# A change to a kernel

A Trainium2 kernel in raw Bass for eight cores. Each change is traced through the code before it is run; then its result is given, and at the end why.

## The inputs

From the reference program:

~~~python
kernel_name = 'mk_adaln_d1_jaxref_r4_1bcd97'
_drawn_inputs = setup_inputs
def setup_inputs(seed: int=0):
    np.random.seed(seed)
    _w = jnp.asarray
    def _L0_attn_setup():
        import jax, jax.numpy as jnp
        import numpy as np
        B, T, K, H = (2, 512, 256, 16)
        key = jax.random.key(seed)
        ks = jax.random.split(key, 9)
        sc = 0.02
        return {'x': jax.random.normal(ks[0], (B, T, K), dtype=jnp.float32), 'Wq_w': jax.random.normal(ks[1], (K, K), dtype=jnp.float32) * sc, 'Wq_b': jax.random.normal(ks[2], (K,), dtype=jnp.float32) * sc, 'Wk_w': jax.random.normal(ks[3], (K, K), dtype=jnp.float32) * sc, 'Wk_b': jax.random.normal(ks[4], (K,), dtype=jnp.float32) * sc, 'Wv_w': jax.random.normal(ks[5], (K, K), dtype=jnp.float32) * sc, 'Wv_b': jax.random.normal(ks[6], (K,), dtype=jnp.float32) * sc, 'Wo_w': jax.random.normal(ks[7], (K, K), dtype=jnp.float32) * sc, 'Wo_b': jax.random.normal(ks[8], (K,), dtype=jnp.float32) * sc}
    _L0_attn_in = _L0_attn_setup()
    def _L0_ffn_setup():
        import jax, jax.numpy as jnp
        import numpy as np
        E = 8
        K = 2
        D = 256
        B, N = (4, 1024)
        DC = 128
        key = jax.random.key(seed)
        ks = jax.random.split(key, 6)
        x = jax.random.normal(ks[0], (B, N, D), jnp.float32)
        cond = jax.random.normal(ks[1], (B, N, DC), jnp.float32)
        mask = jnp.ones((B, N), jnp.float32)
        W_shared = jax.random.normal(ks[2], (D, D), jnp.float32) * 0.02
        W_expert = jax.random.normal(ks[3], (D, D), jnp.float32) * 0.02
        W_gate = jax.random.normal(ks[4], (D, E - 1), jnp.float32) * 0.02
        bias = jnp.zeros((D,), jnp.float32)
        return dict(x=x, cond=cond, mask=mask, W_shared=W_shared, W_expert=W_expert, W_gate=W_gate, bias=bias)
    _L0_ffn_in = _L0_ffn_setup()
    _L0_c = _w((lambda *s: np.random.randn(*s).astype(np.float32) * 0.05)(4, 256))
    _L0_wmod = _w((lambda *s: np.random.randn(*s).astype(np.float32) * 0.05)(256, 6 * 256) * 256 ** (-0.5))
    _d = {'L0_attn_x': _L0_attn_in['x'], 'L0_attn_Wq_w': _L0_attn_in['Wq_w'], 'L0_attn_Wq_b': _L0_attn_in['Wq_b'], 'L0_attn_Wk_w': _L0_attn_in['Wk_w'], 'L0_attn_Wk_b': _L0_attn_in['Wk_b'], 'L0_attn_Wv_w': _L0_attn_in['Wv_w'], 'L0_attn_Wv_b': _L0_attn_in['Wv_b'], 'L0_attn_Wo_w': _L0_attn_in['Wo_w'], 'L0_attn_Wo_b': _L0_attn_in['Wo_b'], 'L0_ffn_cond': _L0_ffn_in['cond'], 'L0_ffn_mask': _L0_ffn_in['mask'], 'L0_ffn_W_shared': _L0_ffn_in['W_shared'], 'L0_ffn_W_expert': _L0_ffn_in['W_expert'], 'L0_ffn_W_gate': _L0_ffn_in['W_gate'], 'L0_ffn_bias': _L0_ffn_in['bias'], 'L0_c': _L0_c, 'L0_wmod': _L0_wmod}
    _x0 = _d['L0_attn_x']
    _d['L0_attn_x'] = jax.random.normal(jax.random.fold_in(jax.random.key(seed), 1), (4, 1024, 256), dtype=_x0.dtype)
    del _x0
    return _d
def setup_inputs(seed=0):
    import zlib
    import numpy as np
    out = dict(_drawn_inputs(seed))
    spreads = {'L0_ffn_bias': (0.0, 0.31)}
    factors = {'L0_attn_Wq_w': 8.0,
     'L0_attn_Wq_b': 8.0,
     'L0_attn_Wk_w': 8.0,
     'L0_attn_Wk_b': 8.0,
     'L0_attn_Wv_w': 8.0,
     'L0_attn_Wv_b': 8.0,
     'L0_attn_Wo_w': 8.0,
     'L0_attn_Wo_b': 8.0,
     'L0_ffn_W_gate': 8.0}
    for name, (base, spread) in spreads.items():
        noise = np.random.default_rng([zlib.crc32(name.encode()), seed]).standard_normal(out[name].shape)
        drawn = base * np.exp(spread * noise) if base else spread * noise
        out[name] = jnp.asarray(drawn.astype(out[name].dtype))
    for name, factor in factors.items():
        out[name] = (out[name] * factor).astype(out[name].dtype)
    return out
~~~

## The kernel

This version passes the check below. Parts that the changes do not touch are left out, as marked.

~~~python
from contextlib import ExitStack
import concourse.bass as bass
from concourse import mybir
from concourse.alu_op_type import AluOpType as ALU
ACT = mybir.ActivationFunctionType
AX = mybir.AxisListType
F32 = mybir.dt.float32
BF16 = mybir.dt.bfloat16
P = 128
CORES = 8
B, T, D = 4, 1024, 256
SHARE = CORES // B
OWN = T // SHARE
H, DH = 16, 16
KT = D // P
NJ = T // P
XN = 2
OT = P // SHARE
NI = OWN // P
NC = 2
CJ, CI = NJ // NC, NI // NC
CK, CQ = T // NC, OWN // NC
BANK = 512
HG = 4
NG = H // HG
GROUPS = NC * NG
HT = H // KT
E_GATE = 7
LN_EPS = 1e-5
GATE_FLOOR = 0.25
SCORE_SCALE = 1.0 / D ** 0.5
MASKED = -1.0e38
NPARTS = 3
Q_PARTS = (1, 2, 0, 0, 0, 1)
K_PARTS = (0, 0, 0, 1, 2, 1)
ROWS = DH * len(Q_PARTS)
M_ROW = ROWS
MROWS = HG * NPARTS
K_ROW = M_ROW + MROWS
ALL_ROWS = K_ROW + 1
TAIL = ALL_ROWS - ROWS
MOD_SA, MOD_CA, MOD_GA, MOD_SB, MOD_CB, MOD_GB = range(6)
def key_blocks():
    tiles = [[] for _ in range(NC)]
    for i in range(NI):
        seen = (i + 1) * 2 * P
        for piece, key0 in enumerate(range(0, seen, BANK)):
            keys = min(BANK, seen - key0)
            heads = BANK // keys
            tiles[i // CI] += [(i, piece, h, heads, key0, keys) for h in range(0, HG, heads)]
    return tiles
MAX_TILES = key_blocks()
PIECES = 1 + max(x[1] for c in MAX_TILES for x in c)
UNITS = [(c, t, j, max(0, OT * j - CQ * c), CQ - max(0, OT * j - CQ * c), j >= CJ * c)
         for c in range(NC) for t in range(NG) for j in range(CJ * (c + 1))]
NU = len(UNITS)
FIRST_UNIT = {g: next(u for u, x in enumerate(UNITS) if NG * x[0] + x[1] == g) for g in range(GROUPS)}
LAST_UNIT = {g: max(u for u, x in enumerate(UNITS) if NG * x[0] + x[1] == g) for g in range(GROUPS)}
NP_BUF = 4
FILL = (34, 5, 1, 3, 8, 1, 1, 12)
M_STEPS = 5
FROM_ACT = ((0, 1, 0),)
QK_ORDER = (("k", 0), ("q", 0), ("k", 1), ("q", 1))
def group(c, t):
    return NG * c + t
def masked_before(u):
    return sum(x[5] for x in UNITS[:u + 1])
ORDER = """
fill 0, silu, heads_rows, k_tails 0, k_tails 1, k_tails 2, stats 0, norm 0 0, rstd 0 0, store 0 0 0,
    q_tails 0, modc 0, k_tails 3, h 0 0, h 0 1, drop_key, spread, part 0 0 1, part 0 0 2, store 0 0 1, store 0 0 2,
    store 0 1 0, part 0 1 1, store 0 1 1, store 0 1 2, fill 1,
    fill 2, part 0 1 2, part 0 2 1, stats 1, qk 0 0, rstd 0 1, qk 0 1, qk 0 2, part 0 2 2,
    norm 0 1, store 0 2 0, qk 0 3, store 0 3 0, store 0 2 1, part 0 3 1, store 0 2 2, gbc, v 0 0,
    v 0 1, modc 1, h 1 0, h 1 1, part 0 3 2, store 0 3 1, score 0 0 0, score 0 1 0, score 0 0 1, qk 1 0, v 1 0,
    store 0 3 2, late, store 1 0 0, store 1 0 1, qk 1 1, score 0 0 2, score 0 0 3, score 0 1 1,
    score 0 0 4, store 1 0 2, store 1 1 0, score 0 0 5, score 0 1 2, split 0 0 0, store 1 1 1, part 1 0 1, qk 1 2,
    part 1 0 2, part 1 1 1, qk 1 3, store 1 1 2, m 0 0, split 0 0 1, store 1 3 0, split 0 0 2, part 1 1 2,
# ... lines 78 to 111 left out
attend 29, on 1 0, weigh 26, weigh 27, score 1 3 2, m 1 2, weigh 28,
attend 30, score 1 3 3, wo 0 0, on 0 1,
attend 31, rstd 1 0, weigh 29, score 1 3 4, on 1 1, score 1 3 5, weigh 30, weigh 31, score 1 3 6, score 1 3 7,
    norm 1 0,
attend 32, wo 1 0, wo 0 1, stats2 0, aggr2 0, wo 1 1, score 1 3 8,
attend 33,
attend 34, bias 0, score 1 3 9, stats2 1, score 1 3 10, weigh 32, score 1 3 11,
attend 35, rstd 1 1, weigh 33, weigh 34, h2 0 0, h2 0 1, aggr2 1, norm 1 1,
attend 36, score 1 3 12, score 1 3 13, split 1 3 0,
attend 37, split 1 3 1, gate 0, split 1 3 2, split 1 3 3, gsoft 0, weigh 35,
# ... lines 122 to 130 left out
attend 47, weigh 43, out 0, weigh 44, weigh 45, weigh 46, weigh 47, out 1, on 2 0, finish 1, on 3 0, turn 1 2,
    turn 1 3, rows 2, on 2 1, on 3 1, stats2 2, aggr2 2, rows 3, rstd 1 2, stats2 3, wo 2 1, aggr2 3, norm 1 2,
    norm 1 3, wo 3 1, fill 3, fill 4, fill 5, fill 6, h2 2 0, h2 2 1, h2 3 0, gsoft 2, gsoft 3, h2 3 1, gate 2,
    ffn 2 0, bias 2, bias 3, gate 3, ffn 2 1, ffn 3 0, ffn 3 1, base 2, gtop 2 3, base 3, rstd 1 3, finish 2, out 2,
    fill 7, finish 3, out 3
"""
PLAN = [tuple(int(x) if x.isdigit() else x for x in step.split()) for step in ORDER.replace("\n", " ").split(",")]
TAKERS = {"modc": "dve", "bvo": "dve", "gbc": "act", "h": "act", "v": "act", "score": "dve", "m": "act", "turn": "dve",
          "wo": "dve", "gate": "act", "ffn": "dve"}
def taker(tile):
    if tile[0] == "h":
        return "dve" if tile[1:] == (0, 1) else "act"
    if tile[0] in ("on", "h2"):
        return "act" if tile[1] < CI else ("act", "dve")[(tile[1] if tile[0] == "on" else tile[2]) % 2]
    if tile[0] == "qk":
        return "dve" if tile[1] == 0 else "act"
    return TAKERS[tile[0]]
TILES = [x for x in PLAN if x[0] in ("qk", "on", "h2") or x[0] in TAKERS]
TILE_AT = {x: n for n, x in enumerate(TILES)}
LAST_I = NI - CI
def taken_by(tile):
    what, *arg = tile
    if what == "gate":
        return ("gsoft", *arg)
    if what == "wo" and LAST_I <= arg[0]:
        return ("bias", arg[0])
    if what == "ffn":
        return ("base", arg[0]) if arg[1] == 0 else ("finish", arg[0])
    return ("part", *arg, 1) if what == "qk" and arg[0] == 0 else tile
TAKE_AT = {x: PLAN.index(taken_by(x)) for x in TILES}
TAKEN = {x: sum(taker(y) == taker(x) and TAKE_AT[y] <= TAKE_AT[x] for y in TILES) for x in TILES}
NX, NT = 3, 3
def banks():
    first, last = PLAN.index(("attend", 0)), PLAN.index(("weigh", NU - 1))
    bank, before, held, in_scores, turn = {}, {}, {}, {}, {"first": 0, "beside": 0, "last": 0}
    kept = {("wo", LAST_I, KT - 1): NX + NT, ("wo", NI - 1, KT - 1): NX + NT - 1}
    for x in TILES:
        when = "first" if PLAN.index(x) < first else "beside" if PLAN.index(x) < last else "last"
# ... lines 169 to 175 left out
BANK_OF, BANK_BEFORE, IN_SCORES = banks()
def adaln_block(nc, x, xo, c_t, wmod, wq_t, wk_t, wv_t, wo_t, wse_t, wgate, bqkv_t, rows, drop_key, out):
    with ExitStack() as ctx:
        def sb(name, shape, dt=F32):
            return ctx.enter_context(nc.sbuf_tensor(name, shape, dt))
        def pb(name, shape, dt=F32):
            return ctx.enter_context(nc.psum_tensor(name, shape, dt))
        def sem(name):
            return ctx.enter_context(nc.semaphore(name))
        wq = sb("wq", [P, KT, D])
        wk = sb("wk", [P, KT, D])
        wv = sb("wv", [P, KT, D])
        wo = sb("wo", [P, KT, D])
        wse = sb("wse", [P, KT, 2, D])
        wg = sb("wg", [P, KT, E_GATE])
        wo_g = sb("wo_g", [P, KT, D])
        wse_g = sb("wse_g", [P, KT, 2, D])
        bqkv = sb("bqkv", [P, 3, KT])
        bqk = bqkv[:, 0:2, :]
        bv_b = sb("bv_b", [P, KT, P])
        bob_bc = sb("bob_bc", [P, 2, D])
        gbias = sb("gbias", [P, 2, D])
        wm = sb("wm", [P, KT, 6, D])
# ... lines 199 to 211 left out
        blank = sb("blank", [P, T], BF16)
        nhalf = sb("nhalf", [P, CJ])
        xs = sb("xs", [P, NJ, D])
        xn = sb("xn", [P, NJ, D])
        ht = sb("ht", [P, KT, T])
        stats = [sb("ln0_st", [P, NJ, 6]), sb("ln1_st", [P, NI, 6])]
        mv = [sb("ln0_mv_", [P, NJ, 2]), sb("ln1_mv_", [P, NI, 2])]
        ve = [sb("ln0_ve", [P, NJ]), sb("ln1_ve", [P, NI])]
        rstd = [sb("ln0_rs", [P, NJ]), sb("ln1_rs", [P, NI])]
        stage = [sb(f"stage{n}", [P, CK if n % 2 == 0 else CQ]) for n in range(4)]
        rest = [sb(f"rest{n}", [P, CK if n % 2 == 0 else CQ]) for n in range(4)]
# ... lines 223 to 233 left out
        on = sb("on", [P, NI, H, DH])
        ont = sb("ont", [P, NI, KT, P])
        x1 = sb("x1", [P, NI, D])
        xn2 = sb("xn2", [P, NI, D])
        ht2 = sb("ht2", [P, KT, OWN])
# ... lines 239 to 256 left out
        work.append(ps_o[:, :])
        x_loaded = [sem(f"x_loaded{n}") for n in range(NJ // XN)]
        c_loaded = sem("c_loaded")
        wm_loaded = [sem(f"wm_loaded{n}") for n in range(2)]
# ... lines 261 to 270 left out
        drop_loaded = sem("drop_loaded")
        late_loaded = sem("late_loaded")
        pool_const = sem("pool_const")
        dve_const = sem("dve_const")
# ... lines 275 to 282 left out
        ln_mv = [[sem(f"ln{s}_mv{c}") for c in range((NC, NI)[s])] for s in range(2)]
        ln_rstd = [[sem(f"ln{s}_rstd{c}") for c in range((NC, NI)[s])] for s in range(2)]
        xn_ready = [[sem(f"xn{s}_ready{c}") for c in range((NC, NI)[s])] for s in range(2)]
        part_ready = [[sem(f"part{p}_ready{c}") for p in range(NPARTS)] for c in range(NC)]
# ... lines 287 to 297 left out
        g_step = [sem(f"g_step{i}") for i in range(NI)]
        out_stored = sem("out_stored")
        LATE = 5
        SCALED = 5
        def tile_wait(engine, tile):
            engine.wait_ge(tile_mm, TILE_AT[tile] + 1)
        def taken(engine, tile):
            engine.wait_ge(tile_dve if taker(tile) == "dve" else tile_act, TAKEN[tile])
        def bank_of(tile):
            return work[BANK_OF[tile]]
        block = ctx.enter_context(nc.Block())
        @block.sync
        def _(sp):
            def store(c, n, part):
                if (c, n, part) in FROM_ACT:
                    return
                which, mt = QK_ORDER[n]
                heads = slice(mt * HT, (mt + 1) * HT)
                sp.wait_ge(part_ready[c][part], n + 1)
                for r, x in enumerate(K_PARTS if which == "k" else Q_PARTS):
                    if x == part:
                        rows_to = slice(r, ROWS, len(Q_PARTS))
                        to = ks[rows_to, heads, c * CK:(c + 1) * CK] if which == "k" else qs[rows_to, c, heads, :]
                        sp.dma_start(to, parts[c][n][:, part, :]).then_inc(stacked[c][n], 16)
            def store_out(i):
                taken(sp, ("ffn", i, 1))
                sp.dma_start(out[i * P:(i + 1) * P, :], res[:, i, :]).then_inc(out_stored, 16)
            def late_loads():
                sp.dma_start(bob_bc[:, :, :].rearrange("p n d -> p (n d)"), rows.to_broadcast([P, 2 * D])
                               ).then_inc(late_loaded, 16)
                sp.dma_start(wo[:, :, :], wo_t.rearrange("(k p) n -> p k n", p=P)).then_inc(late_loaded, 16)
                sp.dma_start(wse[:, :, :, :], wse_t.rearrange("(k p) (e n) -> p k e n", p=P, e=2)
                               ).then_inc(late_loaded, 16)
                sp.dma_start(wg[:, :, :], wgate.rearrange("(k p) n -> p k n", p=P)).then_inc(late_loaded, 16)
                sp.dma_start(x1[:, :, :], xo.rearrange("(i p) d -> p i d", p=P)).then_inc(late_loaded, 16)
            def load_x(j):
                sp.dma_start(xs[:, j:j + XN, :], x[j * P:(j + XN) * P, :].rearrange("(j p) d -> p j d", p=P)
                             ).then_inc(x_loaded[j // XN], 16)
            sp.dma_start(ct[:, :], c_t).then_inc(c_loaded, 16)
            wmv = wmod.rearrange("(k p) (m n) -> p k m n", p=P, m=6)
            for n in range(0, CJ, XN):
                load_x(n)
            sp.dma_start(wm[:, :, MOD_SA:MOD_CA + 1, :], wmv[:, :, MOD_SA:MOD_CA + 1, :]).then_inc(wm_loaded[0], 16)
            sp.dma_start(wk[:, :, :], wk_t.rearrange("(k p) n -> p k n", p=P)).then_inc(wk_loaded, 16)
            sp.dma_start(bqkv[:, :, :], bqkv_t.rearrange("p (w k) -> p w k", w=3)).then_inc(wk_loaded, 16)
            sp.dma_start(wq[:, :, :], wq_t.rearrange("(k p) n -> p k n", p=P)).then_inc(wq_loaded, 16)
            for n in range(CJ, NJ, XN):
                load_x(n)
            sp.dma_start(drop[M_ROW:ALL_ROWS, :], drop_key).then_inc(drop_loaded, 16)
            sp.dma_start(wv[:, :, :], wv_t.rearrange("(k p) n -> p k n", p=P)).then_inc(wv_loaded, 16)
            for m, n in ((MOD_GA, 1), (MOD_SB, 3)):
                sp.dma_start(wm[:, :, m:m + n, :], wmv[:, :, m:m + n, :]).then_inc(wm_loaded[1], 16)
            for what, *arg in PLAN:
                if what == "store":
                    store(*arg)
                elif what == "late":
                    late_loads()
                elif what == "out":
                    store_out(*arg)
            sp.wait_ge(out_stored, 16 * NI)
        @block.gpsimd
        def _(pool):
            def consts():
                pool.memset(nhalf[:, :], -0.5).then_inc(pool_const, 1)
                pool.memset(ident[:, :], 0.0).then_inc(pool_const, 1)
                pool.memset(ident_b[:, :], 0.0).then_inc(pool_const, 1)
                pool.memset(mask_b[:, :], 0.0).then_inc(pool_const, 1)
                pool.wait_ge(pool_const, 4)
                for m in (ident, ident_b):
                    pool.affine_select(out=m[:, :], in_=m[:, :], compare_op=ALU.not_equal, fill=1.0, base=0,
                                       pattern=[[-1, P]], channel_multiplier=1).then_inc(pool_const, 1)
                pool.affine_select(out=mask_b[:, :], in_=mask_b[:, :], compare_op=ALU.is_ge, fill=MASKED, base=1,
                                   pattern=[[-1, 2 * P]], channel_multiplier=2).then_inc(pool_const, 1)
                pool.memset(v[:, :, :, DH:DH + 1], 1.0).then_inc(pool_const, 1)
            def rstd_of(s, c):
                n = 1 if s else CJ
                rows_of = slice(n * c, n * c + n)
                pool.wait_ge(ln_mv[s][c], n)
                pool.tensor_scalar(ve[s][:, rows_of], mv[s][:, rows_of, 1], LN_EPS, None, ALU.add
                                   ).then_inc(ln_rstd[s][c], 1)
                pool.wait_ge(ln_rstd[s][c], 1)
                for i in range(n * c, n * c + n, XN):
                    some = slice(i, i + min(n, XN))
                    pool.tensor_tensor(rstd[s][:, some], ve[s][:, some], nhalf[:, 0:min(n, XN)],
                                       ALU.pow).then_inc(ln_rstd[s][c], 1)
            def rest_of(n):
                taken(pool, ("qk", 1, n))
                pool.wait_ge(part_ready[1][0], n + 1)
                pool.wait_ge(part_ready[0][2], n + 1)
                pool.tensor_tensor(rest[n][:, :], stage[n][:, :], parts[1][n][:, 0, :],
                                   ALU.subtract).then_inc(rest_ready, 1)
            def third_part(n):
                pool.wait_ge(part_ready[1][1], n + 1)
                pool.tensor_tensor(parts[1][n][:, 2, :], rest[n][:, :], parts[1][n][:, 1, :],
                                   ALU.subtract).then_inc(part_ready[1][2], 1)
            def gates():
                taken(pool, ("gbc",))
                pool.tensor_scalar(gsign[:, :, :], gate_bc[:, :, :], 0.0, 2.0, ALU.is_ge, ALU.mult).then_inc(gate_step, 1)
                pool.wait_ge(gate_step, 1)
                pool.tensor_scalar(gsign[:, :, :], gsign[:, :, :], 1.0, None, ALU.subtract).then_inc(gate_step, 1)
                pool.wait_ge(gate_step, 2)
                pool.tensor_tensor(gabs[:, :, :], gate_bc[:, :, :], gsign[:, :, :], ALU.mult).then_inc(gate_step, 1)
                pool.wait_ge(gate_step, 3)
                pool.tensor_scalar(gabs[:, :, :], gabs[:, :, :], GATE_FLOOR, None, ALU.max).then_inc(gate_step, 1)
                pool.wait_ge(gate_step, 4)
                pool.tensor_tensor(gate_bc[:, :, :], gsign[:, :, :], gabs[:, :, :], ALU.mult).then_inc(gate_step, 1)
            def scale(n):
                if n == 0:
                    pool.wait_ge(gate_step, 5)
                    taken(pool, ("bvo",))
                    pool.wait_ge(late_loaded, 16 * LATE)
                    pool.tensor_tensor(gbias[:, :, :], bob_bc[:, :, :], gate_bc[:, :, :], ALU.mult).then_inc(scaled, 1)
                    for k in range(KT):
                        pool.tensor_tensor(wo_g[:, k, :], wo[:, k, :], gate_bc[:, 0, :], ALU.mult).then_inc(scaled, 1)
                elif n == 1:
                    for k in range(KT):
                        pool.tensor_tensor(wse_g[:, k, :, :], wse[:, k, :, :],
                                           gate_bc[:, 1:2, :].to_broadcast([P, 2, D]), ALU.mult).then_inc(scaled, 1)
                else:
                    pool.wait_ge(scaled, 1)
                    for c in range(NC):
                        to = x1[:, CI * c:CI * c + CI, :]
                        pool.tensor_tensor(to, to, gbias[:, 0:1, :].to_broadcast([P, CI, D]),
                                           ALU.add).then_inc(wo_biased, 1)
            def add_bias(i):
                pool.wait_ge(xn_ready[1][i], 1)
                pool.tensor_tensor(x1[:, i, :], x1[:, i, :], gbias[:, 1, :], ALU.add).then_inc(ffn_biased, 1)
            def mask_unit(u):
                pool.wait_ge(exp_done, u + 1)
                pr = probs[u % NP_BUF][:, :, 0:OT]
                pool.affine_select(out=pr, in_=pr, compare_op=ALU.is_ge, fill=0.0, base=1,
                                   pattern=[[0, HG], [2, OT]], channel_multiplier=-1).then_inc(mask_done, 1)
            def heads_rows():
                pool.memset(of_head[:, :], 1.0).then_inc(head_step, 1)
                pool.wait_ge(head_step, 1)
                pool.affine_select(out=of_head[:, :], in_=of_head[:, :], compare_op=ALU.is_ge, fill=0.0, base=-M_ROW,
                                   pattern=[[-NPARTS, HG + 1]], channel_multiplier=1).then_inc(head_step, 1)
                pool.wait_ge(head_step, 2)
                pool.affine_select(out=of_head[:, :], in_=of_head[:, :], compare_op=ALU.is_ge, fill=0.0,
                                   base=M_ROW + NPARTS - 1, pattern=[[NPARTS, HG + 1]], channel_multiplier=-1
                                   ).then_inc(head_step, 1)
            consts()
            for what, *arg in PLAN:
                if what == "heads_rows":
                    heads_rows()
                elif what == "rstd":
                    rstd_of(*arg)
                elif what == "part" and arg[0] == 1:
                    (rest_of if arg[2] == 1 else third_part)(arg[1])
                elif what == "gbc":
                    gates()
                elif what == "scale":
                    scale(*arg)
                elif what == "norm" and arg[0] == 1 and arg[1] < LAST_I:
                    i = arg[1]
                    pool.wait_ge(ln_rstd[1][i], 2)
                    pool.tensor_scalar(xn2[:, i, :], x1[:, i, :], mv[1][:, i, 0:1], rstd[1][:, i:i + 1],
                                       ALU.subtract, ALU.mult).then_inc(xn_ready[1][i], 1)
                elif what == "bias" and arg[0] < LAST_I:
                    add_bias(*arg)
                elif what == "attend" and UNITS[arg[0]][5]:
                    mask_unit(*arg)
        @block.scalar
        def _(act):
            def modulate(c, k):
                if (c, k) == (0, 0):
                    act.wait_ge(mod_step, 1)
                    taken(act, ("modc", 0))
                tile_wait(act, ("h", c, k))
                act.activation(ht[:, k, c * CK:(c + 1) * CK], bank_of(("h", c, k)), ACT.Identity,
                               bias=modc[:, 0, 0, k:k + 1], scale=modc[:, 0, 1, k:k + 1]).then_inc(tile_act, 1)
            def modulate2(i, k):
                if i == 0:
                    act.wait_ge(mod_step, 2)
                    taken(act, ("modc", 1))
                tile_wait(act, ("h2", i, k))
                act.activation(ht2[:, k, i * P:(i + 1) * P], bank_of(("h2", i, k))[:, 0:P], ACT.Identity,
                               bias=modc[:, 1, 0, k:k + 1], scale=modc[:, 1, 1, k:k + 1]).then_inc(tile_act, 1)
            def first_part(c, n):
                which, mt = QK_ORDER[n]
                bias = bqk[:, 0 if which == "q" else 1, mt:mt + 1]
                tile_wait(act, ("qk", c, n))
                wide = CK if which == "k" else CQ
# ... lines 481 to 490 left out
            def second_part(n):
                act.wait_ge(rest_ready, n + 1)
                act.activation(parts[1][n][:, 1, :], rest[n][:, :], ACT.Copy).then_inc(part_ready[1][1], 1)
            def values(c, n):
                tile_wait(act, ("v", c, n))
                if (c, n) == (0, 0):
                    act.wait_ge(pool_const, 8)
                j = CJ * c + 2 * n
                act.activation(v[:, j:j + 2, :, 0:DH], bank_of(("v", c, n)).rearrange("p (j h d) -> p j h d", j=2, d=DH),
                               ACT.Copy).then_inc(tile_act, 1)
            def exps(u):
                c, t, j, first, width, masked = UNITS[u]
                if u >= NP_BUF:
                    act.wait_ge(pv_done, u - NP_BUF + 1)
                act.wait_ge(st_mm, u + 1)
                act.activation(probs[u % NP_BUF][:, :, 0:width], ps_t[u % 2][:, :, 0:width], ACT.Exp,
                               scale=SCORE_SCALE).then_inc(exp_done, 1)
            def maxima_rows(c, t):
                tile_wait(act, ("m", c, t))
                act.activation(qs[M_ROW:M_ROW + MROWS, c, HG * t:HG * (t + 1), :],
                               bank_of(("m", c, t)).bitcast(BF16)[M_ROW:M_ROW + MROWS, 0:CQ]
                               .rearrange("p (o n) -> p o n", o=1).to_broadcast([MROWS, HG, CQ]), ACT.Copy
                               ).then_inc(tile_act, 1)
            def group_out(g):
                act.wait_ge(pv_done, LAST_UNIT[g] + 1)
                if g >= 2:
                    tile_wait(act, ("turn", (g - 2) // NG, (g - 2) % NG))
                act.activation(ot[:, g % 2, :], ps_o[:, 0:CQ], ACT.Copy).then_inc(po_evac, 1)
            def k_tails(h):
                act.wait_ge(blanked, 1)
                act.wait_ge(head_step, 3)
                act.activation(ks[M_ROW:ALL_ROWS, h:H:HG, :],
                               blank[M_ROW:ALL_ROWS, :].rearrange("p (o n) -> p o n", o=1)
                               .to_broadcast([TAIL, NG, T]), ACT.Identity, bias=of_head[M_ROW:ALL_ROWS, h:h + 1]
                               ).then_inc(k_tailed_act, 1)
            act.wait_ge(c_loaded, 16)
            act.activation(ect[:, :], ct[:, :], ACT.Exp, scale=-1.0).then_inc(silu_step, 1)
            for what, *arg in PLAN:
                if what == "k_tails" and arg[0] < 2:
                    k_tails(*arg)
                elif what == "h" and taker((what, *arg)) == "act":
                    modulate(*arg)
                elif what == "h2" and taker((what, *arg)) == "act":
                    modulate2(*arg)
                elif what == "qk":
                    first_part(*arg)
                elif what == "part" and arg[0] == 1 and arg[2] == 1:
                    second_part(arg[1])
                elif what == "v":
                    values(*arg)
                elif what == "gbc":
                    tile_wait(act, ("gbc",))
                    act.activation(gate_bc[:, :, :].rearrange("p e d -> p (e d)"), bank_of(("gbc",)),
                                   ACT.Copy).then_inc(tile_act, 1)
                elif what == "m":
                    maxima_rows(*arg)
                elif what == "attend":
                    exps(*arg)
                elif what == "weigh":
                    for g in range(GROUPS):
                        if LAST_UNIT[g] == arg[0]:
                            group_out(g)
                elif what == "on" and taker((what, *arg)) == "act":
                    i, k = arg
                    tile_wait(act, ("on", i, k))
                    act.activation(ont[:, i, k, :], bank_of(("on", i, k))[:, 0:P], ACT.Copy).then_inc(tile_act, 1)
                elif what == "gsoft":
                    i, = arg
                    act.wait_ge(g_step[i], 1)
                    act.activation(lexp[:, i, 0:E_GATE], bank_of(("gate", i))[:, 0:E_GATE], ACT.Exp, bias=lmin[:, i:i + 1],
                                   accum_out=lsum[:, i:i + 1]).then_inc(tile_act, 1)
        @block.vector
        def _(dve):
            def statistics(s, src, i, c):
                dve.bn_stats(stats[s][:, i, :], src).then_inc(ln_stats[s][c], 1)
            def rows_of(i):
                return x1[:, i, :] if i < LAST_I else bank_of(("wo", i, KT - 1))[:, 0:D]
            def add_bias(i):
                dve.wait_ge(xn_ready[1][i], 1)
                dve.tensor_tensor(x1[:, i, :], rows_of(i), gbias[:, 1, :], ALU.add).then_inc(tile_dve, 1)
            def aggregate(s, c):
                n = 1 if s else CJ
                dve.wait_ge(ln_stats[s][c], n)
                for i in range(n * c, n * c + n):
                    dve.bn_aggr(mv[s][:, i, :], stats[s][:, i, :]).then_inc(ln_mv[s][c], 1)
            def normalise(s, c):
                n = 1 if s else CJ
                for i in range(n * c, n * c + n):
                    dve.wait_ge(ln_rstd[s][c], 2 + (i - n * c) // XN)
                    dve.tensor_scalar((xn2 if s else xn)[:, i, :], rows_of(i) if s else xs[:, i, :], mv[s][:, i, 0:1],
                                      rstd[s][:, i:i + 1], ALU.subtract, ALU.mult).then_inc(xn_ready[s][c], 1)
            def first_norm(c):
                for i in range(CJ * c, CJ * c + CJ):
                    dve.wait_ge(x_loaded[i // XN], 16)
                    statistics(0, xs[:, i, :], i, c)
                aggregate(0, c)
            def modulation(half):
                tile_wait(dve, ("modc", half))
                bank = bank_of(("modc", half))
                dve.tensor_copy(modc[:, half, 0, :], bank[:, 0:KT]).then_inc(mod_step, 1)
                dve.tensor_scalar(modc[:, half, 1, :], bank[:, KT:2 * KT], 1.0, None, ALU.add).then_inc(tile_dve, 1)
            def modulate2(i, k):
                tile_wait(dve, ("h2", i, k))
                taken(dve, ("modc", 1))
                dve.wait_ge(mod_step, 2)
                dve.tensor_scalar(ht2[:, k, i * P:(i + 1) * P], bank_of(("h2", i, k))[:, 0:P], modc[:, 1, 1, k:k + 1],
                                  modc[:, 1, 0, k:k + 1], ALU.mult, ALU.add).then_inc(tile_dve, 1)
            def modulate(c, k):
                tile_wait(dve, ("h", c, k))
                taken(dve, ("modc", 0))
                dve.wait_ge(mod_step, 1)
                dve.tensor_scalar(ht[:, k, c * CK:(c + 1) * CK], bank_of(("h", c, k)), modc[:, 0, 1, k:k + 1],
                                  modc[:, 0, 0, k:k + 1], ALU.mult, ALU.add).then_inc(tile_dve, 1)
            def parts_of(n, part):
                which, mt = QK_ORDER[n]
                to = parts[0][n]
                if part == 1:
# ... lines 608 to 610 left out
                    dve.scalar_tensor_tensor(out=rest[n][:, :], in0=bank_of(("qk", 0, n))[:, 0:wide], scalar=bias,
                                             in1=to[:, 0, :], op0=ALU.add, op1=ALU.subtract).then_inc(tile_dve, 1)
                    taken(dve, ("qk", 0, n))
                    dve.tensor_copy(to[:, 1, :], rest[n][:, :]).then_inc(part_ready[0][1], 1)
# ... lines 615 to 618 left out
            def maximum(c, t, k):
                i, piece, h0, heads, key0, keys = MAX_TILES[c][k]
                if k == 0 and group(c, t) >= 2:
                    dve.wait_ge(m_step[t % 2], M_STEPS * (group(c, t) // 2 - 1) + 2)
                tile_wait(dve, ("score", c, t, k))
                dve.tensor_reduce(mpart[:, t % 2, h0:h0 + heads, i - CI * c, piece],
                                  bank_of(("score", c, t, k))[:, 0:heads * keys].rearrange("p (h n) -> p h n", h=heads),
                                  AX.X, ALU.max).then_inc(tile_dve, 1)
# ... lines 627 to 646 left out
            def turn(c, t):
                tile_wait(dve, ("turn", c, t))
                bank = bank_of(("turn", c, t))[:, 0:CI * P].rearrange("p (i h r) -> p i h r", i=CI, h=HG)
                g = group(c, t)
                dve.reciprocal(rec[:, g, :, :], bank[:, :, :, DH]).then_inc(rec_ready, 1)
                dve.wait_ge(rec_ready, g + 1)
                dve.tensor_tensor(on[:, CI * c:CI * c + CI, HG * t:HG * t + HG, :], bank[:, :, :, 0:DH],
                                  rec[:, g, :, :].rearrange("p i (h o) -> p i h o", o=1).to_broadcast([P, CI, HG, DH]),
                                  ALU.mult).then_inc(tile_dve, 1)
            def output(i, k):
                tile_wait(dve, ("wo", i, k))
                if k == 0:
                    dve.wait_ge(wo_biased, NC)
                else:
                    taken(dve, ("wo", i, k - 1))
                dve.tensor_tensor(x1[:, i, :], bank_of(("wo", i, k))[:, 0:D], x1[:, i, :], ALU.add).then_inc(tile_dve, 1)
            def gate_top(*blocks):
                for i in blocks:
                    taken(dve, ("gate", i))
                    dve.reciprocal(lrec[:, i:i + 1], lsum[:, i:i + 1]).then_inc(g_step[i], 1)
                for i in blocks:
                    dve.wait_ge(g_step[i], 2)
                    dve.tensor_scalar(score[:, i, 0:E_GATE], lexp[:, i, 0:E_GATE], lrec[:, i:i + 1], None,
                                      ALU.mult).then_inc(g_step[i], 1)
                for i in blocks:
                    dve.wait_ge(g_step[i], 3)
                    dve.max(top8[:, i, :], score[:, i, :]).then_inc(g_step[i], 1)
                for i in blocks:
                    dve.wait_ge(g_step[i], 4)
                    dve.tensor_tensor(tsum[:, i:i + 1], top8[:, i, 0:1], top8[:, i, 1:2], ALU.add).then_inc(g_step[i], 1)
                for i in blocks:
                    dve.wait_ge(g_step[i], 5)
                    dve.reciprocal(trec[:, i:i + 1], tsum[:, i:i + 1]).then_inc(g_step[i], 1)
                for i in blocks:
                    dve.wait_ge(g_step[i], 6)
                    dve.tensor_scalar(wtop[:, i, :], top8[:, i, 0:2], trec[:, i:i + 1], None, ALU.mult
                                      ).then_inc(g_step[i], 1)
                for i in blocks:
                    dve.wait_ge(g_step[i], 7)
                    dve.tensor_tensor(wsum[:, i:i + 1], wtop[:, i, 0:1], wtop[:, i, 1:2], ALU.add).then_inc(g_step[i], 1)
            def base(i):
                if i < LAST_I:
                    dve.wait_ge(ffn_biased, i + 1)
                else:
                    taken(dve, ("wo", i, KT - 1))
                tile_wait(dve, ("ffn", i, 0))
                dve.tensor_tensor(y[:, i, :], bank_of(("ffn", i, 0))[:, 0:D], x1[:, i, :], ALU.add).then_inc(tile_dve, 1)
            def finish(i):
                taken(dve, ("ffn", i, 0))
                tile_wait(dve, ("ffn", i, 1))
                dve.wait_ge(g_step[i], 8)
                dve.scalar_tensor_tensor(out=res[:, i, :], in0=bank_of(("ffn", i, 1))[:, 0:D], scalar=wsum[:, i:i + 1],
                                         in1=y[:, i, :], op0=ALU.mult, op1=ALU.add).then_inc(tile_dve, 1)
            def consts():
                dve.memset(blank[:, :], 0.0).then_inc(blanked, 1)
                dve.memset(mpart[:, :, :, :, :], MASKED).then_inc(dve_const, 1)
                dve.memset(score[:, :, E_GATE:], -1.0).then_inc(dve_const, 1)
                dve.memset(ps_o[:, 0:CQ], 0.0).then_inc(dve_const, 1)
            def drop_slot():
                dve.wait_ge(drop_loaded, 16)
                dve.wait_ge(k_tailed_act, 2)
                dve.wait_ge(k_tailed_dve, 2)
                dve.tensor_copy(ks[M_ROW:ALL_ROWS, :, 1:2].rearrange("p (t h) o -> p t (h o)", h=HG),
                                drop[M_ROW:ALL_ROWS, :].rearrange("p (o h) -> p o h", o=1)
                                .to_broadcast([TAIL, NG, HG])).then_inc(slot_dropped, 1)
            def k_tails(h):
                dve.wait_ge(blanked, 1)
                dve.wait_ge(head_step, 3)
                dve.tensor_scalar(ks[M_ROW:ALL_ROWS, h:H:HG, :],
                                  blank[M_ROW:ALL_ROWS, :].rearrange("p (o n) -> p o n", o=1)
                                  .to_broadcast([TAIL, NG, T]), of_head[M_ROW:ALL_ROWS, h:h + 1], None, ALU.add
                                  ).then_inc(k_tailed_dve, 1)
            def q_tails(c):
                dve.tensor_scalar(qs[M_ROW:ALL_ROWS, c, :, :],
                                  blank[M_ROW:ALL_ROWS, 0:CQ].rearrange("p (o n) -> p o n", o=1)
                                  .to_broadcast([TAIL, H, CQ]), of_head[M_ROW:ALL_ROWS, HG:HG + 1], None, ALU.add
                                  ).then_inc(q_tailed[c], 1)
            def silu_of_c():
                dve.wait_ge(silu_step, 1)
                dve.tensor_scalar(ect[:, :], ect[:, :], 1.0, None, ALU.add).then_inc(silu_step, 1)
                dve.wait_ge(silu_step, 2)
                dve.reciprocal(ect[:, :], ect[:, :]).then_inc(silu_step, 1)
                dve.wait_ge(silu_step, 3)
                dve.tensor_tensor(silu[:, :], ct[:, :], ect[:, :], ALU.mult).then_inc(silu_step, 1)
            consts()
            for what, *arg in PLAN:
# ... lines 733 to 742 left out
                elif what == "stats2":
                    i, = arg
                    if i < LAST_I:
                        taken(dve, ("wo", i, KT - 1))
                    else:
                        tile_wait(dve, ("wo", i, KT - 1))
                    statistics(1, rows_of(i), i, i)
                elif what == "aggr2":
                    aggregate(1, *arg)
# ... lines 752 to 757 left out
                elif what == "spread":
                    dve.wait_ge(silu_step, 4)
                    dve.tensor_copy(silu_b[:, :, :], silu[:, :].rearrange("p (k o) -> p k o", o=1)
                                    .to_broadcast([P, KT, P])).then_inc(silu_step, 1)
                    dve.wait_ge(wk_loaded, 32)
                    dve.tensor_copy(bv_b[:, :, :], bqkv[:, 2, :].rearrange("p (k o) -> p k o", o=1)
                                    .to_broadcast([P, KT, P])).then_inc(bv_spread, 1)
                elif what == "bvo":
                    tile_wait(dve, ("bvo",))
                    dve.tensor_tensor(bob_bc[:, 0, :], bob_bc[:, 0, :], bank_of(("bvo",))[:, 0:D],
                                      ALU.add).then_inc(tile_dve, 1)
                elif what == "part" and arg[0] == 0:
                    parts_of(*arg[1:])
# ... lines 771 to 774 left out
                elif what == "turn":
                    turn(*arg)
                elif what == "wo" and arg[0] < LAST_I:
                    output(*arg)
                elif what == "bias" and arg[0] >= LAST_I:
# ... lines 780 to 787 left out
                    tile_wait(dve, ("on", i, k))
                    dve.tensor_copy(ont[:, i, k, :], bank_of(("on", i, k))[:, 0:P]).then_inc(tile_dve, 1)
# ... lines 790 to 798 left out
        def _(pe):
            def claim(tile):
                if BANK_BEFORE[tile]:
                    taken(pe, BANK_BEFORE[tile])
                return bank_of(tile)
# ... lines 804 to 816 left out
            def spread_gates():
                bank = claim(("gbc",))
                pe.wait_ge(silu_step, 5)
                pe.wait_ge(wm_loaded[1], 32)
                for e, m in enumerate((MOD_GA, MOD_GB)):
                    for k in range(KT):
                        mm = pe.matmul(bank[:, e * D:(e + 1) * D], silu_b[:, k, :], wm[:, k, m, :],
                                       start=(k == 0), stop=(k == KT - 1))
                mm.then_inc(tile_mm, 1)
            def value_bias():
                bank = claim(("bvo",))
                pe.wait_ge(late_loaded, 16 * LATE)
                pe.wait_ge(bv_spread, 1)
                for k in range(KT):
                    mm = pe.matmul(bank[:, 0:D], bv_b[:, k, :], wo[:, k, :], start=(k == 0), stop=(k == KT - 1))
                mm.then_inc(tile_mm, 1)
            def transpose_h(c, k):
                bank = claim(("h", c, k))
                for q in range(CJ):
                    pe.wait_ge(xn_ready[0][c], q + 1)
                    mm = pe.transpose(bank[:, q * P:(q + 1) * P], xn[:, CJ * c + q, k * P:(k + 1) * P], ident[:, :])
                mm.then_inc(tile_mm, 1)
# ... lines 839 to 852 left out
            def values(c, n):
                bank = claim(("v", c, n))
                taken(pe, ("h", c, KT - 1))
                pe.wait_ge(wv_loaded, 16)
                for i in range(2):
                    j = CJ * c + 2 * n + i
                    for k in range(KT):
                        mm = pe.matmul(bank[:, i * D:(i + 1) * D], ht[:, k, j * P:(j + 1) * P], wv[:, k, :],
                                       start=(k == 0), stop=(k == KT - 1))
                mm.then_inc(tile_mm, 1)
            def scores(c, t, k):
# ... lines 864 to 878 left out
                if diagonal:
                    to = bank[:, 0:heads * keys].rearrange("p (h n) -> p h n", h=heads)[:, :, keys - 2 * P:keys]
                    mm = pe.matmul(to, ident_b[:, :], mask_b[:, :].rearrange("p (o n) -> p o n", o=1)
                                   .to_broadcast([P, heads, 2 * P]), start=False, stop=True)
                mm.then_inc(tile_mm, 1)
            def transpose_maxima(c, t):
                bank = claim(("m", c, t)).bitcast(BF16)
                pe.wait_ge(m_step[t % 2], M_STEPS * (group(c, t) // 2 + 1))
                for i in range(CI):
                    mm = pe.transpose(bank[M_ROW:M_ROW + MROWS, i * P:(i + 1) * P],
                                      m3[:, t % 2, i, :, :].rearrange("p h r -> p (h r)"), ident_b[:, :])
                mm.then_inc(tile_mm, 1)
# ... lines 891 to 918 left out
            def turn(c, t):
                bank = claim(("turn", c, t))
                g = group(c, t)
                pe.wait_ge(po_evac, g + 1)
                for i in range(CI):
                    mm = pe.transpose(bank[:, i * P:(i + 1) * P], ot[:, g % 2, i * P:(i + 1) * P], ident[:, :])
                mm.then_inc(tile_mm, 1)
            def features(i, k):
                bank = claim(("on", i, k))
                taken(pe, ("turn", i // CI, (k + 1) * NG // KT - 1))
                pe.transpose(bank[:, 0:P], on[:, i, k * HT:(k + 1) * HT, :].rearrange("p h d -> p (h d)"),
                             ident[:, :]).then_inc(tile_mm, 1)
            def project_out(i, k):
                last = i >= LAST_I
                bank = bank_of(("wo", i, k)) if last else claim(("wo", i, k))
                taken(pe, ("on", i, k))
                pe.wait_ge(scaled, SCALED)
                pe.matmul(bank[:, 0:D], ont[:, i, k, :], wo_g[:, k, :], start=not last, stop=True).then_inc(tile_mm, 1)
            def gather_rows(i):
                bank = claim(("wo", i, KT - 1))
                if i == LAST_I:
                    pe.wait_ge(po_evac, GROUPS)
                pe.wait_ge(wo_biased, NC)
                pe.wait_ge(scaled, SCALED)
                pe.matmul(bank[:, 0:D], ident[:, :], x1[:, i, :], start=True, stop=False)
                for k in range(KT - 1):
                    taken(pe, ("on", i, k))
                    pe.matmul(bank[:, 0:D], ont[:, i, k, :], wo_g[:, k, :], start=False, stop=False)
            def transpose_h2(i, k):
                bank = claim(("h2", i, k))
                pe.wait_ge(xn_ready[1][i], 1)
                pe.transpose(bank[:, 0:P], xn2[:, i, k * P:(k + 1) * P], ident[:, :]).then_inc(tile_mm, 1)
            def gate_logits(i):
                bank = claim(("gate", i))
                for k in range(KT):
                    taken(pe, ("h2", i, k))
                for k in range(KT):
                    mm = pe.matmul(bank[:, 0:E_GATE], ht2[:, k, i * P:(i + 1) * P], wg[:, k, :],
                                   start=(k == 0), stop=(k == KT - 1))
                mm.then_inc(tile_mm, 1)
            def ffn(i, e):
                bank = claim(("ffn", i, e))
                if e == 0:
                    for k in range(KT):
                        taken(pe, ("h2", i, k))
                    pe.wait_ge(scaled, SCALED)
                for k in range(KT):
                    mm = pe.matmul(bank[:, 0:D], ht2[:, k, i * P:(i + 1) * P], wse_g[:, k, e, :],
                                   start=(k == 0), stop=(k == KT - 1))
                mm.then_inc(tile_mm, 1)
            def fill(n):
                for _ in range(FILL[n]):
                    pe.matmul(spare[:, 0:2 * P], ident_b[:, :], mask_b[:, :], start=True, stop=True)
            pe.wait_ge(pool_const, 7)
            for what, *arg in PLAN:
# ... lines 974 to 997 left out
                elif what == "on":
                    features(*arg)
                elif what == "rows":
                    gather_rows(*arg)
                elif what == "wo":
                    project_out(*arg)
                elif what == "h2":
# ... lines 1005 to 1009 left out
def kernel(L0_attn_x, L0_attn_Wq_w, L0_attn_Wq_b, L0_attn_Wk_w, L0_attn_Wk_b, L0_attn_Wv_w, L0_attn_Wv_b,
# ... lines 1011 to 1014 left out
    from concourse.bass_utils import run_bass_kernel_spmd
    def rows(a):
        return np.ascontiguousarray(a)
    def turned(a):
        return np.ascontiguousarray(np.asarray(a).T)
    def columns(a):
        return turned(np.asarray(a).reshape(KT, P))
    def heads_inside(a):
        a = np.asarray(a)
        return a.reshape(KT, HT, DH, -1).transpose(0, 2, 1, 3).reshape(a.shape)
    shared = {
        "wmod": rows(L0_wmod), "wq_t": turned(heads_inside(L0_attn_Wq_w)), "wk_t": turned(heads_inside(L0_attn_Wk_w)),
        "wv_t": turned(L0_attn_Wv_w), "wo_t": turned(L0_attn_Wo_w), "wgate": rows(L0_ffn_W_gate),
        "bqkv_t": np.concatenate([columns(a) for a in (heads_inside(L0_attn_Wq_b), heads_inside(L0_attn_Wk_b),
                                                       L0_attn_Wv_b)], 1),
        "wse_t": np.concatenate([turned(L0_ffn_W_shared), turned(L0_ffn_W_expert)], 1),
        "rows": np.concatenate([np.asarray(a) for a in (L0_attn_Wo_b, L0_ffn_bias)]).reshape(1, 2 * D),
    }
# ... lines 1033 to 1045 left out
    args = {n: nc.dram_tensor(n, a.shape, mybir.dt.from_np(a.dtype), kind="ExternalInput").ap()
            for n, a in in_maps[0].items()}
    args["out"] = nc.dram_tensor("out", (OWN, D), F32, kind="ExternalOutput").ap()
# ... lines 1049 to 1053 left out
~~~

## The check

Each version is built for the chip and then run in the instruction-level simulator with its race detector on. The run must end, and the outputs must be finite and agree with the reference within bounds. A version can fail by a data race, a semaphore race, a deadlock, NaN or inf, wrong values, a read of memory that it has not written, or a refusal by the build. The simulator fills memory that was never written with NaN and refuses most reads of bytes that still belong to an earlier tile.

## Change 1, to the kernel above

~~~diff
--- before.py
+++ after.py
@@ -373,13 +373,8 @@
                 n = 1 if s else CJ
                 rows_of = slice(n * c, n * c + n)
                 pool.wait_ge(ln_mv[s][c], n)
-                pool.tensor_scalar(ve[s][:, rows_of], mv[s][:, rows_of, 1], LN_EPS, None, ALU.add
+                pool.tensor_scalar(rstd[s][:, rows_of], mv[s][:, rows_of, 1], LN_EPS, -0.5, ALU.add, ALU.pow
                                    ).then_inc(ln_rstd[s][c], 1)
-                pool.wait_ge(ln_rstd[s][c], 1)
-                for i in range(n * c, n * c + n, XN):
-                    some = slice(i, i + min(n, XN))
-                    pool.tensor_tensor(rstd[s][:, some], ve[s][:, some], nhalf[:, 0:min(n, XN)],
-                                       ALU.pow).then_inc(ln_rstd[s][c], 1)
             def rest_of(n):
                 taken(pool, ("qk", 1, n))
                 pool.wait_ge(part_ready[1][0], n + 1)
@@ -450,7 +445,7 @@
                     scale(*arg)
                 elif what == "norm" and arg[0] == 1 and arg[1] < LAST_I:
                     i = arg[1]
-                    pool.wait_ge(ln_rstd[1][i], 2)
+                    pool.wait_ge(ln_rstd[1][i], 1)
                     pool.tensor_scalar(xn2[:, i, :], x1[:, i, :], mv[1][:, i, 0:1], rstd[1][:, i:i + 1],
                                        ALU.subtract, ALU.mult).then_inc(xn_ready[1][i], 1)
                 elif what == "bias" and arg[0] < LAST_I:
@@ -576,7 +571,7 @@
             def normalise(s, c):
                 n = 1 if s else CJ
                 for i in range(n * c, n * c + n):
-                    dve.wait_ge(ln_rstd[s][c], 2 + (i - n * c) // XN)
+                    dve.wait_ge(ln_rstd[s][c], 1)
                     dve.tensor_scalar((xn2 if s else xn)[:, i, :], rows_of(i) if s else xs[:, i, :], mv[s][:, i, 0:1],
                                       rstd[s][:, i:i + 1], ALU.subtract, ALU.mult).then_inc(xn_ready[s][c], 1)
             def first_norm(c):
~~~

### Trace

1. The diff, hunk by hunk.
- `rstd_of`, on the GpSimd queue: the add of `LN_EPS` into `ve[s]`, the wait on `ln_rstd[s][c]` >= 1 and the loop of `tensor_tensor` pow against `nhalf` go. One `tensor_scalar` with ops `ALU.add, ALU.pow` and scalars `LN_EPS, -0.5` writes `rstd[s][:, rows_of]` from `mv[s][:, rows_of, 1]` and increments `ln_rstd[s][c]` once.
- GpSimd "norm" branch: the wait on `ln_rstd[1][i]` falls from 2 to 1.
- Vector `normalise`: the wait falls from `2 + (i - n*c)//XN` to 1.

2. Semaphore counts before. With s=0, CJ = 8/2 = 4 and XN = 2, so each c had one add and two pows, 3 increments. Vector waited for 2, 2, 3, 3. With s=1, n=1, there was one add and one pow, 2 increments, and waits at 2. After the change each semaphore receives exactly 1, and both printed waits ask for 1. Does any other wait ask for more? Printed users of `ln_rstd` are `rstd_of`, the GpSimd norm branch and `normalise`; all three are updated. The diff's context has no further hit, and the omitted dve dispatch lines would call `normalise`. No starvation is visible.

3. Coverage of columns. For s=0, c=0, `rows_of` is 0:4, for c=1 it is 4:8; the old loop wrote 0:2, 2:4 and 4:6, 6:8. For s=1, c=3 it is 3:4. `rstd[0]` is [P, 8], `rstd[1]` is [P, 4]. Input `mv[s][:, rows_of, 1]` is [128, 4] with step 2, output [128, 4]; shapes agree. The same bytes are written.

4. Ordering on the producer side. `pool.wait_ge(ln_mv[s][c], n)` stays: 4 `bn_aggr` increments for s=0, 1 for s=1, so every mean and variance read is complete. The new instruction reads nothing written by an earlier GpSimd instruction. The removed wait on 1 guarded `ve`, which is no longer touched, so its read-after-write goes with it.

5. Ordering on the consumer side. First trip, Vector with (0,0), i=0: waits for 1, the completion of the single write of columns 0:4, then reads column 0. Last, i=3: the same value covers column 3. For s=1, GpSimd norm for i < LAST_I = 4-2 = 2 waits on its own queue's producer; that wait is an increment attached to the instruction, so the Q7 ordering hazard is closed. For i = 2, 3 Vector waits at 1. Could value 1 be met by another increment? Only one increment per semaphore exists now, so no ambiguity.

6. `nhalf` and `pool_const`. The memset of `nhalf` remains and still increments `pool_const`. Count: 4 memsets, 2 + 1 selects, 1 memset of `v` ones = 8, matching `act.wait_ge(pool_const, 8)`; `pe.wait_ge(pool_const, 7)` keeps its value. An unused `nhalf` and `ve` leave allocations in place and cause no error.

7. Was the removed wait also ordering something else? The old `pool_const` >= 4 wait sits inside `consts` and is untouched. Vector's reads of `mv` in `normalise` depend on its own `bn_aggr`; previously the chain `bn_aggr` -> `ln_mv` -> GpSimd wait -> `ln_rstd` -> Vector closed it. The chain still stands: GpSimd waits for n before the instruction whose increment Vector waits for. Same for the GpSimd read of `mv[1][:, i, 0:1]`.

8. Legality of the operands. Is a fused add and pow with two immediates accepted on GpSimd? The kernel uses `pool.tensor_scalar(..., 0.0, 2.0, ALU.is_ge, ALU.mult)`, so a two-op form with immediates on that queue is in use, and `ALU.pow` is in use there through `tensor_tensor`. Pow as a second op of `tensor_scalar` is not in the kept code. The Trainium skill does not say anything against pow there. All operands lie in SBUF, as the GPSIMD reference requires. Fp32 immediates suit an fp32 stream.

9. Values. The result is (var + 1e-5) ** -0.5, operand order: stream value as base, scalar as exponent, by the same in0-op-scalar reading that `ALU.subtract` with the mean uses. Swapped, it would be -0.5 to a fractional power, which would be NaN; but the subtract form in `normalise`, x - mean, fixes the order. The intermediate is positive: variance >= 0 plus 1e-5. Rounding of the intermediate, fp32 in either case, is the same or negligible.

10. Timing. Vector now waits for all four columns before i=0; the producer depends only on earlier Vector `bn_aggr`, which precede in program order ("stats 0" before "norm 0 0"). In PLAN, "rstd 0 0" is printed after "norm 0 0", but that is a different engine's queue, and GpSimd before it has only `consts` and `heads_rows`. For (1,0), "rstd 1 0" precedes "norm 1 0" on GpSimd. No cycle.

11. Forecast. Counts, coverage and ordering all close. The riskiest new access is Vector's read of `rstd[0]` columns 2 and 3 at value 1, closed by the single write of `rstd[s][:, rows_of]` carrying that increment. Residual doubt is the unseen acceptance of pow as second op. A pass is expected.

Verdict before the run: it passes the check (chance of passing: 88 in 100).

### Result

The version was refused by the build.

~~~text
AssertionError: tensor_scalar on nc.gpsimd: op0=add and op1=pow must each be one of bypass, add, subtract, mult, max, min, is_equal, is_gt, is_ge, is_le, is_lt, the Pool engine's TENSOR_SCALAR op set (neuron-cc: NCC_IXCG966 "Instruction engine check failed (Pool)"; a bit-vector op pair is a Vector-engine-only form there, NCC_IBIR766). not_equal and the bit-vector ops run on nc.vector.tensor_scalar; divide, pow, mod and abs_max on neither engine's tensor_scalar
  line 1044, in kernel: adaln_block(nc, **args)
  line 358, in adaln_block: @block.gpsimd
  line 439, in _: rstd_of(*arg)
  line 376, in rstd_of: pool.tensor_scalar(rstd[s][:, rows_of], mv[s][:, rows_of, 1], LN_EPS, -0.5, ALU.add, ALU.pow
~~~

## Trying a fix

The message rejects the instruction itself: `tensor_scalar` on `nc.gpsimd` with op0=add and op1=pow. Its Pool op set contains add but not pow, and it says that pow runs on neither engine's `tensor_scalar`. The call is the one in `rstd_of`, where the change moved `ALU.pow` out of a `tensor_tensor`, the form that passed in the original kernel. Step 8 raised this doubt but let it pass. No other printed `tensor_scalar` uses pow. A repair needs the add as a `tensor_scalar` and the pow as a `tensor_tensor` against `nhalf`, which has CJ = 4 columns, so one pow still writes all n columns. The intermediate in `ve` needs a completion wait: counting the add on `ln_mv[s][c]` leaves one `ln_rstd` increment and the consumers' waits for 1 unchanged.

~~~diff
--- before.py
+++ after.py
@@ -374,6 +374,9 @@
                 rows_of = slice(n * c, n * c + n)
                 pool.wait_ge(ln_mv[s][c], n)
-                pool.tensor_scalar(rstd[s][:, rows_of], mv[s][:, rows_of, 1], LN_EPS, -0.5, ALU.add, ALU.pow
-                                   ).then_inc(ln_rstd[s][c], 1)
+                pool.tensor_scalar(ve[s][:, rows_of], mv[s][:, rows_of, 1], LN_EPS, None, ALU.add
+                                   ).then_inc(ln_mv[s][c], 1)
+                pool.wait_ge(ln_mv[s][c], n + 1)
+                pool.tensor_tensor(rstd[s][:, rows_of], ve[s][:, rows_of], nhalf[:, 0:n],
+                                   ALU.pow).then_inc(ln_rstd[s][c], 1)
             def rest_of(n):
                 taken(pool, ("qk", 1, n))
~~~

Both instruction forms passed in the original kernel. `ln_mv[s][c]` reaches n from `bn_aggr` and n + 1 only from the add, which follows the wait for n, so the pow reads finished `ve` columns. The pow's single increment meets every wait for 1 and covers 4 columns, or 1. The new risk is a left-out use of `ln_mv`, though a wait for n would still hold. That risk looks small, so a pass is expected. Chance of passing: 95 in 100.

The patched version passed the check.

The run confirms that the build accepts the separated add and pow, that one `tensor_tensor` pow covers all `n` columns, and that `ln_mv` at `n + 1` orders the `ve` read; it was not run on a chip. The patch cures the fault for the check. It gives up the single fused instruction and brings back the use of `ve` and `nhalf` and one wait. It still does without the loop over pairs of columns, and the consumers still wait for 1.

## Why change 1 failed

An ALU op is legal only in an instruction whose own op set on that engine holds it. The build applies this rule while it traces `rstd_of`, before any semaphore or value matters. Before the change the power ran as a `tensor_tensor` with its exponent in a tile of -0.5, and only the add used an immediate.

On a chip. The build refuses this version, so no program exists and nothing reaches a chip.

The trace in hindsight. Step 8 went wrong. It asked the right question, then treated two separate facts as one: a two-op `tensor_scalar` with immediates exists in `gates`, and `ALU.pow` exists in a `tensor_tensor`. It noted that "Pow as a second op of `tensor_scalar` is not in the kept code" and still took the lack of an objection as support. Neither fact covers the pair. Step 11 then named Vector's read of `rstd[0]` as the riskiest point and expected a pass, although the open point was whether the instruction is legal at all.

The printed code held a strong hint. The kernel keeps a constant tile, `pool.memset(nhalf[:, :], -0.5)`, only to feed the exponent as a tensor, while the neighbouring add uses an immediate. Before the change, every printed GpSimd `tensor_scalar` used only add, subtract, mult, max or `is_ge`. The loop over pairs of columns was no part of that need: the patched version takes the power of 4 columns at once.

Step 9 inferred pow's operand order and value for an instruction that could not be built, so no run tested that claim. The counts in steps 2 and 6, 1 increment of each `ln_rstd` semaphore and 8 of `pool_const`, are right, and both hold in the patched version too.

To carry over. When a change moves an ALU op into another kind of instruction, as here from `tensor_tensor` into `tensor_scalar`, or to another engine, check that op against the op set of the new instruction on its engine; its use in another instruction on the same queue is no evidence, and a constant tile that stands in for an immediate is a warning.
